# A change to a kernel

A Trainium2 kernel in Tile for eight cores. Each change is traced through the code before it is run; then its result is given, and at the end why.

## The inputs

From the reference program:

~~~python
kernel_name = 'mk_seq_postln_d1_jaxref_r8_f10af3'
~~~

The reference program's inputs, by name, type and shape, before any split over the cores:

~~~text
L0_attn_x: bfloat16 [4, 512, 128]
L0_attn_W_qkv: bfloat16 [384, 128]
L0_attn_W_out: bfloat16 [128, 128]
L0_ffn_gate_w: bfloat16 [64, 128]
L0_ffn_gate_bias: bfloat16 [64]
L0_ffn_Wg: bfloat16 [64, 88, 128]
L0_ffn_Wu: bfloat16 [64, 88, 128]
L0_ffn_Wd: bfloat16 [64, 128, 88]
L0_ffn_Sg: bfloat16 [176, 128]
L0_ffn_Su: bfloat16 [176, 128]
L0_ffn_Sd: bfloat16 [128, 176]
~~~

## The kernel

This version passes the check below.

~~~python
import numpy as np
import ml_dtypes
import concourse.bass as bass
from concourse import mybir
F32 = mybir.dt.float32
BF = mybir.dt.bfloat16
F16 = mybir.dt.float16
ACT = mybir.ActivationFunctionType
ALU = mybir.AluOpType
CORES = ("core_a", "core_b", "hbm")
SC = 0.0625
DEN_MIN = 1e-6 * (8.0 ** 0.5) * SC
def input_shard_spec():
    return {
        "L0_attn_x": (("core_a", "core_b"), None, None),
        "L0_ffn_Wg": (CORES, None, None),
        "L0_ffn_Wu": (CORES, None, None),
        "L0_ffn_Wd": (CORES, None, None),
        "L0_ffn_Sg": (CORES, None),
        "L0_ffn_Su": (CORES, None),
        "L0_ffn_Sd": (None, CORES),
    }
def _tables():
    p = np.arange(128)
    causal = (p[:, None] <= p[None, :]) * SC
    head = (p[:, None] // 8 == np.arange(16)[None, :]) * SC
    blk = np.repeat(head[:, :, None], 9, axis=2).reshape(128, 144)
    jm = (p[:, None] // 8 % 4 == np.arange(4)[None, :]).astype(np.float32)
    fl = np.tile(np.array([[0.0, 1.0]], np.float32), (128, 1))
    c32 = np.concatenate([jm, fl], axis=1).astype(np.float32)
    tab = np.concatenate([causal.astype(np.float16), blk.astype(np.float16),
                          np.ascontiguousarray(c32).view(np.float16)], axis=1)
    e2 = np.zeros((65, 8, 128))
    for c in range(8):
        for r in range(120):
            e2[8 * c + r % 8, c, r] = 1.0
        e2[64, c, 120:] = 1.0
    return np.ascontiguousarray(tab), e2.reshape(65, 1024).astype(ml_dtypes.bfloat16)
def kernel(tc, ins, outs):
    nc = tc.nc
    PE, DVE, ACTE, POOL, SP = nc.tensor, nc.vector, nc.scalar, nc.gpsimd, nc.sync
    ins = {k: v[tuple(slice(None) for _ in v.shape)] for k, v in ins.items()}
    out = outs[0][:, :, :]
    tab_np, e2_np = _tables()
    tab_d = nc.inline_tensor(tab_np, "ctab")
    e2_d = nc.inline_tensor(e2_np, "e2tab")
    x_d = ins["L0_attn_x"]
    from contextlib import ExitStack
    with ExitStack() as es:
        cst = es.enter_context(tc.sbuf_pool(name="cst", bufs=1))
        wk = es.enter_context(tc.sbuf_pool(name="wk", bufs=1))
        rot = es.enter_context(tc.sbuf_pool(name="rot", bufs=6))
        ps = es.enter_context(tc.psum_pool(name="ps", bufs=7))
        pacc = es.enter_context(tc.psum_pool(name="pacc", bufs=1))
        def bank(dt=F32):
            return ps.tile([128, 512 if dt == F32 else 1024], dt, name="bank", tag="bank")
        wA = wk.tile([128, 8, 1152], BF, name="wA")
        wB = wk.tile([128, 8, 1152], BF, name="wB")
        every = wk.tile([128, 8, 256], BF, name="every")
        cc = es.enter_context(tc.collective(replica_groups=[list(range(8))],
                                            shared_outs=[wA[:], wB[:], every[:]], sems=3))
        es.enter_context(tc.manual_schedule())
        def send(k, dst, src):
            n = cc.remote_dma_broadcast_einops(dst[:], src, remote_sem=cc.sems[k], repeat="R p f -> S p R f")
            cc.wait_inc(cc.sems[k], n, acquire=[dst[:]])
        xs = wk.tile([128, 4, 128], BF, name="xs")
        wq = wk.tile([128, 3, 128], BF, name="wq")
        natG = wk.tile([128, 768], BF, name="natG")
        natU = wk.tile([128, 768], BF, name="natU")
        natD = wk.tile([128, 768], BF, name="natD")
        tab = cst.tile([128, 284], F16, name="tab")
        wo = wk.tile([128, 128], BF, name="wo")
        gw = wk.tile([64, 128], BF, name="gw")
        gbias = cst.tile([128, 64], BF, name="gbias")
        e2 = cst.tile([65, 8, 128], BF, name="e2")
        SP.dma_start(out=xs[:], in_=x_d[0].rearrange("(c p) e -> p c e", p=128))
        ACTE.dma_start(out=wq[:], in_=ins["L0_attn_W_qkv"].rearrange("(s o) e -> o s e", o=128))
        DVE.memset(natG[96:128, :], 0.0)
        DVE.memset(natU[96:128, :], 0.0)
        DVE.memset(natD[:], 0.0)
        gu = []
        for nat, w, s in ((natG, "L0_ffn_Wg", "L0_ffn_Sg"), (natU, "L0_ffn_Wu", "L0_ffn_Su")):
            W = ins[w].rearrange("e i h -> e (i h)")
            S = ins[s].rearrange("i h -> (i h)")
            gu.append([(nat[0:112, :], W[:, 0:14 * 768].rearrange("e (i f) -> i e f", i=14)),
                       (nat[112:120, 0:512], W[:, 14 * 768:88 * 128]),
                       (nat[120:123, :], S[0:3 * 768].rearrange("(r f) -> r f", r=3)),
                       (nat[123:124, 0:512], S[3 * 768:22 * 128].rearrange("(r f) -> r f", r=1))])
        for k in range(4):
            SP.dma_start(out=gu[0][k][0], in_=gu[0][k][1])
            ACTE.dma_start(out=gu[1][k][0], in_=gu[1][k][1])
            if k == 0:
                SP.dma_start(out=tab[:], in_=tab_d[:, :])
        SP.dma_start(out=wo[:], in_=ins["L0_attn_W_out"])
        SP.dma_start(out=gw[:], in_=ins["L0_ffn_gate_w"])
        SP.dma_start(out=gbias[:], in_=ins["L0_ffn_gate_bias"].partition_broadcast(128))
        SP.dma_start(out=e2[:], in_=e2_d[:, :].rearrange("k (c r) -> k c r", c=8))
        ACTE.preload_act_table(ACT.Exp)
        idb = cst.tile([128, 128], BF, name="idb")
        idh = cst.tile([128, 128], F16, name="idh")
        idf = cst.tile([128, 128], F32, name="idf")
        neg = cst.tile([128, 128], BF, name="neg")
        def ident(t):
            POOL.memset(t[:], 0.0)
            POOL.affine_select(out=t[:], in_=t[:], compare_op=ALU.not_equal, fill=1.0,
                               base=0, pattern=[[-1, 128]], channel_multiplier=1)
        ident(idb)
        nD = natD[:].rearrange("h (e i) -> h e i", e=8)
        POOL.dma_start(out=nD[:, :, 0:88], in_=ins["L0_ffn_Wd"].rearrange("e h i -> h e i"))
        POOL.dma_start(out=nD[:, 0:3, 90:96], in_=ins["L0_ffn_Sd"][:, 0:18].rearrange("h (r t) -> h r t", t=6))
        POOL.dma_start(out=nD[:, 3, 90:94], in_=ins["L0_ffn_Sd"][:, 18:22])
        POOL.memset(neg[:], 0.0)
        POOL.affine_select(out=neg[:], in_=neg[:], compare_op=ALU.is_ge, fill=-1.0e30,
                           base=0, pattern=[[1, 128]], channel_multiplier=-1)
        POOL.tensor_copy(idh[:], idb[:])
        ident(idf)
        ones = cst.tile([1, 128], BF, name="ones")
        mone = cst.tile([128, 1], F32, name="mone")
        V = wk.tile([128, 4, 16, 9], F16, name="V")
        DVE.memset(ones[:], 1.0)
        DVE.memset(mone[:], -1.0)
        DVE.memset(V[:, :, :, 8:9], 1.0)
        one512 = ones[:].unsqueeze(1).to_broadcast([1, 4, 128])
        one256 = ones[:].unsqueeze(1).to_broadcast([1, 2, 128])
        half_pe = PE.partition_id() % 2
        half_dv = DVE.partition_id() % 2
        xT = wk.tile([128, 512], BF, name="xT")
        wqT = wk.tile([128, 384], BF, name="wqT")
        pb = bank(BF)
        for c in range(4):
            PE.transpose(pb[:, c * 128:(c + 1) * 128], xs[:, c, :], idb[:])
        DVE.tensor_copy(xT[:], pb[:, 0:512])
        pb = bank(BF)
        for c in range(3):
            PE.transpose(pb[:, c * 128:(c + 1) * 128], wq[:, c, :], idb[:])
        ACTE.copy(wqT[:], pb[:, 0:384])
        own = xT[:, bass.ds(half_pe * 256, 256)]
        pqk = bank()
        PE.matmul(pqk[:].rearrange("p (a b) -> p a b", b=128), lhsT=ones[:], rhs=one512, start=True, stop=False,
                  skip_group_check=True)
        PE.matmul(pqk[:, 0:256], lhsT=wqT[:, 0:128], rhs=own, start=False, stop=False, skip_group_check=True)
        PE.matmul(pqk[:, 256:512], lhsT=wqT[:, 128:256], rhs=own, start=False, stop=True, skip_group_check=True)
        qkT = wk.tile([128, 512], F16, name="qkT")
        eqk = wk.tile([128, 512], F32, name="eqk")
        ACTE.activation(eqk[:], pqk[:], ACT.Exp, bias=mone[:])
        DVE.scalar_tensor_tensor(qkT[:], eqk[:], 1.0, pqk[:], op0=ALU.min, op1=ALU.max)
        jm = tab[:, 272:280].bitcast(F32)
        fl = tab[:, 280:284].bitcast(F32)
        qx = wk.tile([128, 4, 256], F16, name="qx")
        for j in range(4):
            eng = DVE if j < 2 else POOL
            eng.tensor_scalar(qx[:, j, :], qkT[:, 0:256], jm[:, j:j + 1], None, op0=ALU.mult)
        K = wk.tile([128, 4, 128], F16, name="K")
        for g in (1, 0):
            pkv = bank()
            for c in range(2):
                if g == 0:
                    lt = xT[:, c * 128:(c + 1) * 128]
                else:
                    lt = xT[:, bass.ds(half_pe * 256 + c * 128, 128)]
                PE.matmul(pkv[:, c * 256:(c + 1) * 256], lhsT=lt, rhs=wqT[:, 128:384], start=(c == 0), stop=False,
                          skip_group_check=True)
                PE.matmul(pkv[:, c * 256:c * 256 + 128], lhsT=ones[:], rhs=ones[:],
                          start=False, stop=(c == 1), skip_group_check=True)
            pv = pkv[:].rearrange("p (c s d) -> p c s d", c=2, s=2)
            ek = rot.tile([128, 2, 128], F32, name="ek")
            ACTE.activation(ek[:], pv[:, :, 0, :], ACT.Exp, bias=mone[:])
            DVE.scalar_tensor_tensor(K[:, 2 * g:2 * g + 2, :], ek[:], 1.0, pv[:, :, 0, :], op0=ALU.min, op1=ALU.max)
            ACTE.copy(V[:, 2 * g:2 * g + 2, :, 0:8], pv[:, :, 1, :].rearrange("p c (h d) -> p c h d", h=16))
        ACTE.preload_act_table(ACT.Silu)
        mineA = wk.tile([128, 3, 384], BF, name="mineA")
        mineB = wk.tile([128, 3, 384], BF, name="mineB")
        def wtrans(w, nat):
            pb = bank(BF)
            for t in range(6):
                if w < 2:
                    src = nat[:, t * 128:(t + 1) * 128]
                else:
                    src = natP[:, t, :]
                PE.transpose(pb[:, t * 128:(t + 1) * 128], src, idb[:])
            return pb
        att = [wk.tile([128, 4, 4, 128], F16, name=f"att{c}") for c in range(2)]
        causal4 = tab[:, 0:128].unsqueeze(1).to_broadcast([128, 4, 128])
        neg4 = neg[:].unsqueeze(1).to_broadcast([128, 4, 128])
        def scores(c, r):
            on_act = r % 2 == 1
            pa = bank()
            pa3 = pa[:].rearrange("p (j l) -> p j l", j=4)
            if on_act:
                PE.matmul(pa3, lhsT=idb[:], rhs=neg4, start=True, stop=False)
            PE.matmul(pa3, lhsT=qkT[32 * r:32 * r + 32, 256 + c * 128:256 + (c + 1) * 128],
                      rhs=qx[32 * r:32 * r + 32, :, c * 128:(c + 1) * 128], start=not on_act, stop=True)
            if on_act:
                ACTE.activation(att[c][:, r], pa3, ACT.Relu, scale=SC)
            else:
                DVE.tensor_tensor(att[c][:, r], pa3, causal4, op=ALU.mult)
        natP = wk.tile([128, 6, 128], BF, name="natP")
        for a in (0, 3):
            POOL.tensor_copy(natP[:, a:a + 3, :].rearrange("h t (i e) -> h t i e", e=8),
                             natD[:].rearrange("h (e i t) -> h t i e", e=8, t=6)[:, a:a + 3])
        pG = wtrans(0, natG)
        ACTE.copy(mineA[:, 0], pG[:, 0:384])
        pU = wtrans(1, natU)
        ACTE.copy(mineA[:, 1], pU[:, 0:384])
        pD = wtrans(2, natD)
        ACTE.copy(mineA[:, 2], pD[:, 0:384])
        send(0, wA, mineA[:].rearrange("p w f -> p (w f)"))
        for r in range(4):
            scores(0, r)
        DVE.tensor_copy(mineB[:, 0], pG[:, 384:768])
        DVE.tensor_copy(mineB[:, 1], pU[:, 384:768])
        DVE.tensor_copy(mineB[:, 2], pD[:, 384:768])
        send(1, wB, mineB[:].rearrange("p w f -> p (w f)"))
        flag = cst.tile([128, 1], F32, name="flag")
        DVE.tensor_copy(flag[:], fl[:, bass.ds(half_dv, 1)])
        smask = cst.tile([128, 288], F16, name="smask")
        DVE.tensor_scalar(smask[:, 0:144], tab[:, 128:272], flag[:], None, op0=ALU.mult)
        DVE.tensor_copy(smask[:, 144:288], tab[:, 128:272])
        pS = bank()
        Vf = V[:].rearrange("p c h d -> p c (h d)")
        PE.matmul(pS[:, 0:144], lhsT=K[:, 0, :], rhs=Vf[:, 0, :], start=True, stop=False, skip_group_check=True)
        PE.matmul(pS[:, 0:144], lhsT=K[:, 1, :], rhs=Vf[:, 1, :], start=False, stop=False, skip_group_check=True)
        PE.matmul(pS[:, 144:288], lhsT=K[:, 2, :], rhs=Vf[:, 2, :], start=False, stop=True, skip_group_check=True)
        S = wk.tile([128, 288], F16, name="S")
        DVE.tensor_tensor(S[:], pS[:, 0:288], smask[:], op=ALU.mult)
        for r in range(4):
            scores(1, r)
        pb = bank(BF)
        PE.transpose(pb[:, 0:128], wo[:], idb[:])
        PE.transpose(pb[:, 128:192], gw[:], idb[0:64, 0:64])
        woT = wk.tile([128, 128], F16, name="woT")
        gwT = wk.tile([128, 64], F32, name="gwT")
        ACTE.copy(woT[:], pb[:, 0:128])
        ACTE.copy(gwT[:], pb[:, 128:192])
        pn = bank()
        for c in range(2):
            qc = qkT[:, c * 128:(c + 1) * 128]
            po = pn[:, c * 144:(c + 1) * 144]
            PE.matmul(po, lhsT=qc, rhs=S[:, 0:144], start=(c == 0), stop=False, skip_group_check=True)
            if c == 1:
                PE.matmul(po, lhsT=qc, rhs=S[:, 144:288], start=False, stop=False, skip_group_check=True)
            for h in range(16):
                PE.matmul(po[:, h * 9:(h + 1) * 9], lhsT=att[c][:, h // 4, h % 4, :], rhs=V[:, 2 + c, h, :],
                          start=False, stop=(h == 15 and c == 1), skip_group_check=True)
        pnv = pn[:, 0:288].rearrange("p (g d) -> p g d", d=9)
        rden = wk.tile([128, 32], F32, name="rden")
        DVE.tensor_scalar(rden[:], pnv[:, :, 8], DEN_MIN, None, op0=ALU.max)
        DVE.reciprocal(rden[:], rden[:])
        ao = wk.tile([128, 2, 128], F16, name="ao")
        DVE.tensor_tensor(ao[:].rearrange("p c (h d) -> p (c h) d", d=8), pnv[:, :, 0:8],
                          rden[:].unsqueeze(2).to_broadcast([128, 32, 8]), op=ALU.mult)
        pb = ps.tile([128, 1024], F16, name="bank16", tag="bank")
        for c in range(2):
            PE.transpose(pb[:, c * 128:(c + 1) * 128], ao[:, c, :], idh[:])
        aoT = wk.tile([128, 256], F16, name="aoT")
        DVE.tensor_copy(aoT[:], pb[:, 0:256])
        py = bank()
        for c in range(2):
            PE.matmul(py[:, c * 128:(c + 1) * 128], lhsT=aoT[:, c * 128:(c + 1) * 128], rhs=woT[:],
                      start=True, stop=True)
        mhalf = cst.tile([128, 2], F32, name="mhalf")
        POOL.memset(mhalf[:], -0.5)
        def layernorm(y, dst, nm):
            st = wk.tile([128, 2, 6], F32, name=nm + "st")
            mv = wk.tile([128, 2, 2], F32, name=nm + "mv")
            for c in range(2):
                DVE.bn_stats(st[:, c, :], y[c])
            for c in range(2):
                DVE.bn_aggr(mv[:, c, :], st[:, c, :])
            rs = wk.tile([128, 2], F32, name=nm + "rs")
            DVE.tensor_scalar(rs[:], mv[:, :, 1], 1e-5, None, op0=ALU.add)
            POOL.tensor_tensor(rs[:], rs[:], mhalf[:], op=ALU.pow)
            for c in range(2):
                DVE.tensor_scalar(dst[:, c, :], y[c], mv[:, c, 0:1], rs[:, c:c + 1],
                                  op0=ALU.subtract, op1=ALU.mult)
        y1 = wk.tile([128, 2, 128], F32, name="y1")
        DVE.tensor_tensor(y1[:], py[:, 0:256].rearrange("p (c e) -> p c e", c=2),
                          xs[:, bass.ds(half_dv * 2, 2), :], op=ALU.add)
        x1 = wk.tile([128, 2, 128], F32, name="x1")
        layernorm([y1[:, 0, :], y1[:, 1, :]], x1, "n1")
        pf = bank()
        for c in range(2):
            PE.transpose(pf[:, c * 128:(c + 1) * 128], x1[:, c, :], idf[:])
        xb = wk.tile([128, 256], BF, name="xb")
        xf = wk.tile([128, 256], F32, name="xf")
        ACTE.copy(xb[:], pf[:, 0:256])
        DVE.tensor_copy(xf[:], pf[:, 0:256])
        pO = pacc.tile([128, 256], F32, name="pO")
        pairs = []
        for buf in (wA, wB):
            tl = [(c, t) for c in range(8) for t in range(3)]
            for k in range(0, 24, 2):
                pairs.append((buf[:].rearrange("p c (w t r) -> p c w t r", w=3, t=3), tl[k:k + 2]))
        n = len(pairs)
        ms = wk.tile([128, n, 512], BF, name="ms")
        rwx = wk.tile([128, 8, 256], BF, name="rwx")
        gu_banks = {}
        def gu_mm(i):
            W, tl = pairs[i]
            pg, pu = bank(), bank()
            for w, pp in ((0, pg), (1, pu)):
                for k, (c, t) in enumerate(tl):
                    PE.matmul(pp[:, k * 256:(k + 1) * 256], lhsT=W[:, c, w, t, :], rhs=xb[:], start=True, stop=True)
            gu_banks[i] = (pg, pu)
        def act_part(i, evac):
            pg, pu = gu_banks[i]
            s = rot.tile([128, 512], BF, name="s")
            ACTE.activation(s[:], pg[:], ACT.Silu)
            u = pu
            if evac:
                u = rot.tile([128, 512], BF, name="u")
                ACTE.copy(u[:], pu[:])
            gu_banks[i] = (s, u)
        def mul_part(i, eng):
            s, u = gu_banks.pop(i)
            eng.tensor_tensor(ms[:, i, :], s[:], u[:], op=ALU.mult)
        hs = {}
        def hh_part(i, eng):
            W, tl = pairs[i]
            c0, c1 = tl[0][0], tl[1][0]
            hh = rot.tile([128, 2, 256], BF, name="hh")
            r2 = rwx[:, c0, :].unsqueeze(1).to_broadcast([128, 2, 256]) if c0 == c1 else rwx[:, c0:c1 + 1, :]
            eng.tensor_tensor(hh[:], ms[:, i, :].rearrange("p (k t) -> p k t", k=2), r2, op=ALU.mult)
            hs[i] = hh
        def down(i):
            W, tl = pairs[i]
            hh = hs.pop(i)
            for k, (c, t) in enumerate(tl):
                hv = hh[:, k, :].rearrange("p (t b) -> p b t", b=2)
                for b in range(2):
                    PE.matmul(pO[:, b * 128:(b + 1) * 128], lhsT=hv[:, b, :], rhs=W[:, c, 2, t, :],
                              start=False, stop=(i == n - 1 and k == 1 and b == 1), skip_group_check=True)
        pl = bank()
        sc = wk.tile([128, 2, 64], F32, name="sc")
        th = wk.tile([128, 2, 64], F32, name="th")
        gb2 = cst.tile([128, 64], F32, name="gb2")
        sf = wk.tile([128, 2, 64], F32, name="sf")
        m8 = wk.tile([128, 16, 8], F32, name="m8")
        gs = wk.tile([128, 2, 8], F32, name="gs")
        g8 = wk.tile([128, 2, 8], F32, name="g8")
        gr = wk.tile([128, 2, 8], F32, name="gr")
        mk = wk.tile([128, 2, 64], F32, name="mk")
        t8 = wk.tile([128, 2, 8], F32, name="t8")
        tr = wk.tile([128, 2, 64], F32, name="tr")
        sel = wk.tile([128, 2, 64], F32, name="sel")
        ws = wk.tile([128, 2], F32, name="ws")
        rw = wk.tile([128, 2, 64], BF, name="rw")
        rwT = wk.tile([65, 256], BF, name="rwT")
        POOL.memset(rwT[64:65, :], 1.0)
        sfg = sf[:].rearrange("p c (g e) -> p (c g) e", e=8)
        def r_router():
            for c in range(2):
                PE.matmul(pl[:, c * 64:(c + 1) * 64], lhsT=xf[:, c * 128:(c + 1) * 128], rhs=gwT[:],
                          start=True, stop=True)
            for b in range(2):
                PE.matmul(pO[:, b * 128:(b + 1) * 128], lhsT=xf[:].rearrange("p (t b) -> p b t", b=2)[:, b, :],
                          rhs=idf[:], start=(b == 0), stop=False, skip_group_check=True)
            ACTE.activation(th[:], pl[:, 0:128].rearrange("p (c e) -> p c e", c=2), ACT.Tanh, scale=0.5)
        def r0():
            DVE.tensor_scalar(sc[:], th[:], 0.5, 0.5, op0=ALU.mult, op1=ALU.add)
            DVE.tensor_tensor(sf[:], sc[:], gbias[:].unsqueeze(1).to_broadcast([128, 2, 64]), op=ALU.add)
        def r1():
            for g in range(16):
                DVE.max(out=m8[:, g, :], in_=sfg[:, g, :])
        def r2():
            DVE.tensor_tensor(gs[:].rearrange("p c g -> p (c g)"), m8[:, :, 0], m8[:, :, 1], op=ALU.add)
        def r3():
            for c in range(2):
                DVE.max(out=g8[:, c, :], in_=gs[:, c, :])
        def r4():
            DVE.memset(g8[:, :, 4:8], -3.0e38)
            for c in range(2):
                DVE.match_replace(out=gr[:, c, :], in_to_replace=g8[:, c, :], in_values=gs[:, c, :],
                                  imm_value=-1.0e38)
        def r5():
            DVE.scalar_tensor_tensor(mk[:].rearrange("p c (g e) -> p (c g) e", e=8),
                                     gr[:].rearrange("p c g -> p (c g)").unsqueeze(2).to_broadcast([128, 16, 8]),
                                     -1.0e38, sfg, op0=ALU.is_equal, op1=ALU.mult)
        def r6():
            for c in range(2):
                DVE.max(out=t8[:, c, :], in_=mk[:, c, :])
        def r7():
            for c in range(2):
                DVE.match_replace(out=tr[:, c, :], in_to_replace=t8[:, c, :], in_values=mk[:, c, :],
                                  imm_value=-1.0e38)
        def r8():
            for c in range(2):
                DVE.scalar_tensor_tensor(sel[:, c, :], tr[:, c, :], -1.0e38, sc[:, c, :], op0=ALU.is_equal,
                                         op1=ALU.mult, accum_out=ws[:, c:c + 1])
        def r9():
            DVE.tensor_scalar(ws[:], ws[:], 1e-20, None, op0=ALU.add)
        def r10():
            DVE.reciprocal(ws[:], ws[:])
        def r11():
            for c in range(2):
                DVE.tensor_scalar(rw[:, c, :], sel[:, c, :], ws[:, c:c + 1], 2.5, op0=ALU.mult, op1=ALU.mult)
        def r12():
            pb = bank(BF)
            for c in range(2):
                PE.transpose(pb[0:64, c * 128:(c + 1) * 128], rw[:, c, :], idb[:])
            DVE.tensor_copy(rwT[0:64, :], pb[0:64, 0:256])
        def r13(q):
            pe = bank()
            for k in range(2):
                PE.matmul(pe[:, k * 256:(k + 1) * 256], lhsT=e2[:, 2 * q + k, :], rhs=rwT[:], start=True, stop=True)
            (ACTE.copy if q % 2 else DVE.tensor_copy)(rwx[:, 2 * q:2 * q + 2, :].rearrange("p c t -> p (c t)"), pe[:])
        gu_mm(0)
        r_router()
        act_part(0, True)
        mul_part(0, POOL)
        r0()
        steps = [[r1, r2], [r3, r4], [r5, r6], [r7, r8], [r9, r10, r11]]
        for i in range(1, 6):
            gu_mm(i)
            act_part(i, True)
            mul_part(i, POOL)
            for f in steps[i - 1]:
                f()
        gu_mm(6)
        act_part(6, False)
        r12()
        gu_mm(7)
        act_part(7, False)
        mul_part(6, DVE)
        for q in range(4):
            r13(q)
        mul_part(7, DVE)
        done = 0
        for i in range(8, n):
            gu_mm(i)
            ev = i % 2 == 0
            act_part(i, ev)
            mul_part(i, DVE)
            for _ in range(2 if done + 2 < i else 1):
                if done < i - 1:
                    hh_part(done, POOL if done % 2 == 0 else DVE)
                    down(done)
                    done += 1
        while done < n:
            hh_part(done, DVE)
            down(done)
            done += 1
        fin = wk.tile([128, 2, 128], BF, name="fin")
        layernorm([pO[:, 0:128], pO[:, 128:256]], fin, "n2")
        send(2, every, fin[:].rearrange("p c e -> p (c e)"))
        of = out.rearrange("b t e -> (b t) e").rearrange("(r p b) e -> p r (b e)", r=8, b=2)
        SP.dma_start(out=of, in_=every[:])
~~~

## The check

Each version is built for the chip and then run in the instruction-level simulator with its race detector on. The run must end, and the outputs must be finite and agree with the reference within bounds. A version can fail by a data race, a semaphore race, a deadlock, NaN or inf, wrong values, a read of memory that it has not written, or a refusal by the build. The simulator fills memory that was never written with NaN and refuses most reads of bytes that still belong to an earlier tile. Tile gives a tile its slot at its first write; tiles of one tag take their slots in the order in which the code first writes them, while other ready work may be reordered; a deadlock over slots is found when the kernel is built.

## Change 1, to the kernel above

~~~diff
--- before.py
+++ after.py
@@ -54,11 +54,12 @@
         pacc = es.enter_context(tc.psum_pool(name="pacc", bufs=1))
         def bank(dt=F32):
             return ps.tile([128, 512 if dt == F32 else 1024], dt, name="bank", tag="bank")
-        wA = wk.tile([128, 8, 1152], BF, name="wA")
-        wB = wk.tile([128, 8, 1152], BF, name="wB")
+        wA = wk.tile([128, 8, 768], BF, name="wA")
+        wB = wk.tile([128, 8, 768], BF, name="wB")
+        wD = wk.tile([128, 8, 768], BF, name="wD")
         every = wk.tile([128, 8, 256], BF, name="every")
         cc = es.enter_context(tc.collective(replica_groups=[list(range(8))],
-                                            shared_outs=[wA[:], wB[:], every[:]], sems=3))
+                                            shared_outs=[wA[:], wD[:], wB[:], every[:]], sems=4))
         es.enter_context(tc.manual_schedule())
         def send(k, dst, src):
             n = cc.remote_dma_broadcast_einops(dst[:], src, remote_sem=cc.sems[k], repeat="R p f -> S p R f")
@@ -73,7 +74,7 @@
         gw = wk.tile([64, 128], BF, name="gw")
         gbias = cst.tile([128, 64], BF, name="gbias")
         e2 = cst.tile([65, 8, 128], BF, name="e2")
-        SP.dma_start(out=xs[:], in_=x_d[0].rearrange("(c p) e -> p c e", p=128))
+        SP.dma_start(out=xs[:], in_=x_d[0].rearrange("(p c) e -> p c e", p=128))
         ACTE.dma_start(out=wq[:], in_=ins["L0_attn_W_qkv"].rearrange("(s o) e -> o s e", o=128))
         DVE.memset(natG[96:128, :], 0.0)
         DVE.memset(natU[96:128, :], 0.0)
@@ -86,16 +87,21 @@
                        (nat[112:120, 0:512], W[:, 14 * 768:88 * 128]),
                        (nat[120:123, :], S[0:3 * 768].rearrange("(r f) -> r f", r=3)),
                        (nat[123:124, 0:512], S[3 * 768:22 * 128].rearrange("(r f) -> r f", r=1))])
-        for k in range(4):
-            SP.dma_start(out=gu[0][k][0], in_=gu[0][k][1])
-            ACTE.dma_start(out=gu[1][k][0], in_=gu[1][k][1])
-            if k == 0:
-                SP.dma_start(out=tab[:], in_=tab_d[:, :])
+        def ld(eng, w, k):
+            eng.dma_start(out=gu[w][k][0], in_=gu[w][k][1])
+        ld(ACTE, 1, 0)
+        ACTE.preload_act_table(ACT.Exp)
+        ld(SP, 0, 0)
+        SP.dma_start(out=tab[:], in_=tab_d[:, :])
+        ld(SP, 0, 1)
+        ld(SP, 1, 1)
+        for w in range(2):
+            for k in (2, 3):
+                ld(SP, w, k)
         SP.dma_start(out=wo[:], in_=ins["L0_attn_W_out"])
         SP.dma_start(out=gw[:], in_=ins["L0_ffn_gate_w"])
         SP.dma_start(out=gbias[:], in_=ins["L0_ffn_gate_bias"].partition_broadcast(128))
         SP.dma_start(out=e2[:], in_=e2_d[:, :].rearrange("k (c r) -> k c r", c=8))
-        ACTE.preload_act_table(ACT.Exp)
         idb = cst.tile([128, 128], BF, name="idb")
         idh = cst.tile([128, 128], F16, name="idh")
         idf = cst.tile([128, 128], F32, name="idf")
@@ -122,19 +128,21 @@
         DVE.memset(V[:, :, :, 8:9], 1.0)
         one512 = ones[:].unsqueeze(1).to_broadcast([1, 4, 128])
         one256 = ones[:].unsqueeze(1).to_broadcast([1, 2, 128])
-        half_pe = PE.partition_id() % 2
         half_dv = DVE.partition_id() % 2
-        xT = wk.tile([128, 512], BF, name="xT")
         wqT = wk.tile([128, 384], BF, name="wqT")
         pb = bank(BF)
         for c in range(4):
             PE.transpose(pb[:, c * 128:(c + 1) * 128], xs[:, c, :], idb[:])
-        DVE.tensor_copy(xT[:], pb[:, 0:512])
+        pbt = pb[:, 0:512].rearrange("p (c t) -> p t c", c=4)
+        xo = wk.tile([128, 256], BF, name="xo")
+        xp = wk.tile([128, 256], BF, name="xp")
+        DVE.tensor_copy(xo[:].rearrange("p (t c) -> p t c", c=4), pbt[:, bass.ds(half_dv * 64, 64), :])
+        DVE.tensor_copy(xp[:].rearrange("p (t c) -> p t c", c=4), pbt[:, 0:64, :])
         pb = bank(BF)
         for c in range(3):
             PE.transpose(pb[:, c * 128:(c + 1) * 128], wq[:, c, :], idb[:])
         ACTE.copy(wqT[:], pb[:, 0:384])
-        own = xT[:, bass.ds(half_pe * 256, 256)]
+        own = xo[:]
         pqk = bank()
         PE.matmul(pqk[:].rearrange("p (a b) -> p a b", b=128), lhsT=ones[:], rhs=one512, start=True, stop=False,
                   skip_group_check=True)
@@ -148,16 +156,15 @@
         fl = tab[:, 280:284].bitcast(F32)
         qx = wk.tile([128, 4, 256], F16, name="qx")
         for j in range(4):
-            eng = DVE if j < 2 else POOL
-            eng.tensor_scalar(qx[:, j, :], qkT[:, 0:256], jm[:, j:j + 1], None, op0=ALU.mult)
+            if j < 2:
+                DVE.tensor_scalar(qx[:, j, :], qkT[:, 0:256], jm[:, j:j + 1], None, op0=ALU.mult)
+            else:
+                ACTE.activation(qx[:, j, :], qkT[:, 0:256], ACT.Copy, scale=jm[:, j:j + 1])
         K = wk.tile([128, 4, 128], F16, name="K")
         for g in (1, 0):
             pkv = bank()
             for c in range(2):
-                if g == 0:
-                    lt = xT[:, c * 128:(c + 1) * 128]
-                else:
-                    lt = xT[:, bass.ds(half_pe * 256 + c * 128, 128)]
+                lt = (xp, xo)[g][:, c * 128:(c + 1) * 128]
                 PE.matmul(pkv[:, c * 256:(c + 1) * 256], lhsT=lt, rhs=wqT[:, 128:384], start=(c == 0), stop=False,
                           skip_group_check=True)
                 PE.matmul(pkv[:, c * 256:c * 256 + 128], lhsT=ones[:], rhs=ones[:],
@@ -167,9 +174,7 @@
             ACTE.activation(ek[:], pv[:, :, 0, :], ACT.Exp, bias=mone[:])
             DVE.scalar_tensor_tensor(K[:, 2 * g:2 * g + 2, :], ek[:], 1.0, pv[:, :, 0, :], op0=ALU.min, op1=ALU.max)
             ACTE.copy(V[:, 2 * g:2 * g + 2, :, 0:8], pv[:, :, 1, :].rearrange("p c (h d) -> p c h d", h=16))
-        ACTE.preload_act_table(ACT.Silu)
-        mineA = wk.tile([128, 3, 384], BF, name="mineA")
-        mineB = wk.tile([128, 3, 384], BF, name="mineB")
+        mines = [wk.tile([128, 768], BF, name=f"mine{k}") for k in range(3)]
         def wtrans(w, nat):
             pb = bank(BF)
             for t in range(6):
@@ -182,12 +187,15 @@
         att = [wk.tile([128, 4, 4, 128], F16, name=f"att{c}") for c in range(2)]
         causal4 = tab[:, 0:128].unsqueeze(1).to_broadcast([128, 4, 128])
         neg4 = neg[:].unsqueeze(1).to_broadcast([128, 4, 128])
+        sbanks = {}
+        def premask(c, r):
+            pa = bank()
+            PE.matmul(pa[:].rearrange("p (j l) -> p j l", j=4), lhsT=idb[:], rhs=neg4, start=True, stop=False)
+            sbanks[c, r] = pa
         def scores(c, r):
-            on_act = r % 2 == 1
-            pa = bank()
+            on_act = (c, r) in sbanks
+            pa = sbanks[c, r] if on_act else bank()
             pa3 = pa[:].rearrange("p (j l) -> p j l", j=4)
-            if on_act:
-                PE.matmul(pa3, lhsT=idb[:], rhs=neg4, start=True, stop=False)
             PE.matmul(pa3, lhsT=qkT[32 * r:32 * r + 32, 256 + c * 128:256 + (c + 1) * 128],
                       rhs=qx[32 * r:32 * r + 32, :, c * 128:(c + 1) * 128], start=not on_act, stop=True)
             if on_act:
@@ -198,19 +206,29 @@
         for a in (0, 3):
             POOL.tensor_copy(natP[:, a:a + 3, :].rearrange("h t (i e) -> h t i e", e=8),
                              natD[:].rearrange("h (e i t) -> h t i e", e=8, t=6)[:, a:a + 3])
+        premask(0, 1)
+        premask(0, 3)
         pG = wtrans(0, natG)
-        ACTE.copy(mineA[:, 0], pG[:, 0:384])
+        scores(0, 0)
+        scores(0, 1)
+        scores(0, 2)
+        scores(0, 3)
         pU = wtrans(1, natU)
-        ACTE.copy(mineA[:, 1], pU[:, 0:384])
+        ACTE.copy(mines[0][:, 0:384], pG[:, 0:384])
+        DVE.tensor_copy(mines[0][:, 384:768], pU[:, 0:384])
+        send(0, wA, mines[0][:])
+        premask(1, 1)
+        premask(1, 3)
+        scores(1, 0)
+        scores(1, 1)
         pD = wtrans(2, natD)
-        ACTE.copy(mineA[:, 2], pD[:, 0:384])
-        send(0, wA, mineA[:].rearrange("p w f -> p (w f)"))
-        for r in range(4):
-            scores(0, r)
-        DVE.tensor_copy(mineB[:, 0], pG[:, 384:768])
-        DVE.tensor_copy(mineB[:, 1], pU[:, 384:768])
-        DVE.tensor_copy(mineB[:, 2], pD[:, 384:768])
-        send(1, wB, mineB[:].rearrange("p w f -> p (w f)"))
+        DVE.tensor_copy(mines[1][:], pD[:, 0:768])
+        send(1, wD, mines[1][:])
+        scores(1, 2)
+        scores(1, 3)
+        ACTE.copy(mines[2][:, 0:384], pG[:, 384:768])
+        ACTE.copy(mines[2][:, 384:768], pU[:, 384:768])
+        send(2, wB, mines[2][:])
         flag = cst.tile([128, 1], F32, name="flag")
         DVE.tensor_copy(flag[:], fl[:, bass.ds(half_dv, 1)])
         smask = cst.tile([128, 288], F16, name="smask")
@@ -223,8 +241,6 @@
         PE.matmul(pS[:, 144:288], lhsT=K[:, 2, :], rhs=Vf[:, 2, :], start=False, stop=True, skip_group_check=True)
         S = wk.tile([128, 288], F16, name="S")
         DVE.tensor_tensor(S[:], pS[:, 0:288], smask[:], op=ALU.mult)
-        for r in range(4):
-            scores(1, r)
         pb = bank(BF)
         PE.transpose(pb[:, 0:128], wo[:], idb[:])
         PE.transpose(pb[:, 128:192], gw[:], idb[0:64, 0:64])
@@ -242,6 +258,11 @@
             for h in range(16):
                 PE.matmul(po[:, h * 9:(h + 1) * 9], lhsT=att[c][:, h // 4, h % 4, :], rhs=V[:, 2 + c, h, :],
                           start=False, stop=(h == 15 and c == 1), skip_group_check=True)
+        py = bank()
+        for c in range(2):
+            PE.matmul(py[:, c * 128:(c + 1) * 128], lhsT=xo[:, c * 128:(c + 1) * 128], rhs=idb[:],
+                      start=(c == 0), stop=False, skip_group_check=True)
+        ACTE.preload_act_table(ACT.Silu)
         pnv = pn[:, 0:288].rearrange("p (g d) -> p g d", d=9)
         rden = wk.tile([128, 32], F32, name="rden")
         DVE.tensor_scalar(rden[:], pnv[:, :, 8], DEN_MIN, None, op0=ALU.max)
@@ -254,10 +275,9 @@
             PE.transpose(pb[:, c * 128:(c + 1) * 128], ao[:, c, :], idh[:])
         aoT = wk.tile([128, 256], F16, name="aoT")
         DVE.tensor_copy(aoT[:], pb[:, 0:256])
-        py = bank()
         for c in range(2):
             PE.matmul(py[:, c * 128:(c + 1) * 128], lhsT=aoT[:, c * 128:(c + 1) * 128], rhs=woT[:],
-                      start=True, stop=True)
+                      start=False, stop=(c == 1), skip_group_check=True)
         mhalf = cst.tile([128, 2], F32, name="mhalf")
         POOL.memset(mhalf[:], -0.5)
         def layernorm(y, dst, nm):
@@ -273,11 +293,8 @@
             for c in range(2):
                 DVE.tensor_scalar(dst[:, c, :], y[c], mv[:, c, 0:1], rs[:, c:c + 1],
                                   op0=ALU.subtract, op1=ALU.mult)
-        y1 = wk.tile([128, 2, 128], F32, name="y1")
-        DVE.tensor_tensor(y1[:], py[:, 0:256].rearrange("p (c e) -> p c e", c=2),
-                          xs[:, bass.ds(half_dv * 2, 2), :], op=ALU.add)
         x1 = wk.tile([128, 2, 128], F32, name="x1")
-        layernorm([y1[:, 0, :], y1[:, 1, :]], x1, "n1")
+        layernorm([py[:, 0:128], py[:, 128:256]], x1, "n1")
         pf = bank()
         for c in range(2):
             PE.transpose(pf[:, c * 128:(c + 1) * 128], x1[:, c, :], idf[:])
@@ -290,13 +307,14 @@
         for buf in (wA, wB):
             tl = [(c, t) for c in range(8) for t in range(3)]
             for k in range(0, 24, 2):
-                pairs.append((buf[:].rearrange("p c (w t r) -> p c w t r", w=3, t=3), tl[k:k + 2]))
+                pairs.append((buf[:].rearrange("p c (w t r) -> p c w t r", w=2, t=3), tl[k:k + 2],
+                              0 if buf is wA else 3))
         n = len(pairs)
         ms = wk.tile([128, n, 512], BF, name="ms")
         rwx = wk.tile([128, 8, 256], BF, name="rwx")
         gu_banks = {}
         def gu_mm(i):
-            W, tl = pairs[i]
+            W, tl, tb = pairs[i]
             pg, pu = bank(), bank()
             for w, pp in ((0, pg), (1, pu)):
                 for k, (c, t) in enumerate(tl):
@@ -316,19 +334,19 @@
             eng.tensor_tensor(ms[:, i, :], s[:], u[:], op=ALU.mult)
         hs = {}
         def hh_part(i, eng):
-            W, tl = pairs[i]
+            W, tl, tb = pairs[i]
             c0, c1 = tl[0][0], tl[1][0]
             hh = rot.tile([128, 2, 256], BF, name="hh")
             r2 = rwx[:, c0, :].unsqueeze(1).to_broadcast([128, 2, 256]) if c0 == c1 else rwx[:, c0:c1 + 1, :]
             eng.tensor_tensor(hh[:], ms[:, i, :].rearrange("p (k t) -> p k t", k=2), r2, op=ALU.mult)
             hs[i] = hh
         def down(i):
-            W, tl = pairs[i]
+            W, tl, tb = pairs[i]
             hh = hs.pop(i)
             for k, (c, t) in enumerate(tl):
                 hv = hh[:, k, :].rearrange("p (t b) -> p b t", b=2)
                 for b in range(2):
-                    PE.matmul(pO[:, b * 128:(b + 1) * 128], lhsT=hv[:, b, :], rhs=W[:, c, 2, t, :],
+                    PE.matmul(pO[:, b * 128:(b + 1) * 128], lhsT=hv[:, b, :], rhs=wD[:, c, (tb + t) * 128:(tb + t + 1) * 128],
                               start=False, stop=(i == n - 1 and k == 1 and b == 1), skip_group_check=True)
         pl = bank()
         sc = wk.tile([128, 2, 64], F32, name="sc")
@@ -404,42 +422,48 @@
             for k in range(2):
                 PE.matmul(pe[:, k * 256:(k + 1) * 256], lhsT=e2[:, 2 * q + k, :], rhs=rwT[:], start=True, stop=True)
             (ACTE.copy if q % 2 else DVE.tensor_copy)(rwx[:, 2 * q:2 * q + 2, :].rearrange("p c t -> p (c t)"), pe[:])
+        EARLY = 9
         gu_mm(0)
         r_router()
         act_part(0, True)
         mul_part(0, POOL)
-        r0()
-        steps = [[r1, r2], [r3, r4], [r5, r6], [r7, r8], [r9, r10, r11]]
-        for i in range(1, 6):
+        steps = {1: [r0, r1], 2: [r2, r3, r4], 3: [r5, r6], 4: [r7, r8], 5: [r9, r10], 6: [r11]}
+        for i in range(1, EARLY):
             gu_mm(i)
-            act_part(i, True)
-            mul_part(i, POOL)
-            for f in steps[i - 1]:
+            if i == 7:
+                r12()
+            y = i < 6
+            act_part(i, y)
+            for f in steps.get(i, []):
                 f()
-        gu_mm(6)
-        act_part(6, False)
-        r12()
-        gu_mm(7)
-        act_part(7, False)
-        mul_part(6, DVE)
+            mul_part(i, POOL if y else DVE)
         for q in range(4):
             r13(q)
-        mul_part(7, DVE)
-        done = 0
-        for i in range(8, n):
+        done, sent = 0, 0
+        def hh_some(k):
+            nonlocal done
+            for _ in range(k):
+                if done < n:
+                    hh_part(done, POOL if done % 3 == 2 else DVE)
+                    done += 1
+        hh_some(1)
+        for i in range(EARLY, n):
             gu_mm(i)
-            ev = i % 2 == 0
-            act_part(i, ev)
+            while sent < done - 1:
+                down(sent)
+                sent += 1
+            act_part(i, i % 2 == 0)
+            hh_some(1)
             mul_part(i, DVE)
-            for _ in range(2 if done + 2 < i else 1):
-                if done < i - 1:
-                    hh_part(done, POOL if done % 2 == 0 else DVE)
-                    down(done)
-                    done += 1
+            hh_some(1 if i % 3 else 0)
         while done < n:
-            hh_part(done, DVE)
-            down(done)
-            done += 1
+            hh_some(2)
+            while sent < done - 1:
+                down(sent)
+                sent += 1
+        while sent < n:
+            down(sent)
+            sent += 1
         fin = wk.tile([128, 2, 128], BF, name="fin")
         layernorm([pO[:, 0:128], pO[:, 128:256]], fin, "n2")
         send(2, every, fin[:].rearrange("p c e -> p (c e)"))
~~~

### Trace

1. The hunks, in order.
 - `wA`, `wB` shrink to 768 columns; `wD` is new; `shared_outs` has four buffers; `sems=4`.
 - `xs` is loaded as `"(p c) e -> p c e"`.
 - Weight loads move to `ld`, mostly on SP; the Exp preload moves earlier.
 - `xT` and `half_pe` give way to `xo` and `xp`, read from PSUM by DVE.
 - `qx` columns 2 and 3 move from POOL to ACT.
 - `lt` comes from `xp` or `xo`.
 - `mineA`/`mineB` become `mines[0..2]`.
 - `premask` opens score banks early (tag `bank`, 7 slots); score and transpose order changes; three sends use `sems[0..2]`.
 - `py` opens early with the residual; `y1` goes.
 - `pairs` gains `tb`; `down` reads `wD`.
 - The main loop is rewritten around `EARLY`, `hh_some`, `done` and `sent`.

2. Tokens. Partition p, chunk c of `xs` now holds token 4p+c. After the transposes, column c*128+p of `pb` holds that token. `pbt` is `"p (c t) -> p t c"`, so element (t, c) is token 4t+c. `xo` takes t from `half_dv * 64` for 64 rows, which is 256 consecutive tokens from 256*half; `xp` takes 0 to 255. Both are stored as `"p (t c)"`, so they are in token order. A bf16 read of PSUM by VectorE at element alignment is allowed by the Trainium skill's PSUM page, and the offset is 0 or 128 bytes. The layout closes.

3. Loads. `gu[0][0..3]` go out as `ld(SP,0,0)`, `ld(SP,0,1)`, then k=2,3 for w=0. `gu[1][0]` goes on ACT, `gu[1][1]` and k=2,3 on SP. That is eight loads for eight entries, with the DVE memsets written before them. `tab` is loaded once. Nothing is missing.

4. ACT on `qx`. `ACTE.activation(qx[:, j, :], qkT[:, 0:256], ACT.Copy, scale=jm[:, j:j + 1])` reads SBUF and takes a `[128,1]` fp32 scale; the Trainium skill's ScalarE page allows a per-partition scale pointer. The values are the same product as before.

5. Bank slots. From `pG` the first writes run `pG`, s(0,0), s(0,2), `pU`, m(1,1), m(1,3), s(1,0), `pD`. `pG` stays live until `ACTE.copy(mines[2][:, 0:384], pG[:, 384:768])`. Could `pD`, seven tiles after `pG`, wait for the slot of `pG` for ever? Slots come from a free pool. When `pD` is written, the readers of s(0,0), s(0,2) and s(1,0) have all been issued, so other slots can be had; `pG`, `pU` and m(1,3) are the long-lived ones. No cycle follows.

6. Premask groups. `premask` writes a whole bank with `start=True, stop=False`; `scores` adds with `start=not on_act`, that is False. No other tile shares the bank while it is open, so no `first_mm` clears its bits. ACT Relu follows the second matmul. This closes.

7. `py`. The first matmul has `start=(c == 0)`; the c=1 write finds its bits cleared by that start and overwrites. The two `woT` matmuls then add, as the Trainium skill's PSUM page gives for a flagless matmul. `xo` transposed through `idb` gives token rows, so the residual is correct. `layernorm` reads `py[:, 0:128]` and `py[:, 128:256]`, one PSUM tensor input per instruction.

8. Weights. `mines[0]` holds G and U tiles 0 to 2, `mines[2]` tiles 3 to 5, `mines[1]` all six D tiles. The view `w=2, t=3` covers 6*128 = 768 columns. `down` reads `(tb + t) * 128` with tb 0 for `wA` and 3 for `wB`, at most 5*128+128 = 768. Indices agree.

9. Semaphores. `send(2, wB, mines[2][:])` uses `cc.sems[2]`. The last send is an unchanged line: `send(2, every, fin[:].rearrange("p c e -> p (c e)"))`, also `cc.sems[2]`, while `sems=4` makes a `sems[3]` that nothing uses. Can an increment for `every` meet a wait for `wB`? A fast core sends `every` after all `wB` data have reached itself; that says nothing of a slow core's `wB` arriving at a third core. The third core's wait on `sems[2]` could be filled partly by the fast core's `every`. That is a possible semaphore race, dependent on timing and on how `wait_inc` is checked, which is not printed.

10. The main loop. n is 2 buffers * 12 = 24 pairs, i runs 9 to 23. `hh_some(1)` before the loop handles index 0, done=1. Each trip calls `hh_some(1)` before `mul_part(i, DVE)` and `hh_some(1 if i % 3 else 0)` after it. The only guard is `if done < n`; the old guard `if done < i - 1` is gone. Can `hh_part` overtake `mul_part`?
 - i=9: index 1; done=2.
 - i=10: 2, 3; done=4.
 - i=11: 4, 5; done=6.
 - Each three trips add 5: done=7, 9, 11 after i=12, 13, 14; 12, 14, 16 after 15, 16, 17; 17, 19, 21 after 18, 19, 20.
 - i=20 itself: index 19 before `mul_part(20)`, index 20 after it. Still in order.
 - i=21: done=21, so the first `hh_some(1)` runs `hh_part(21)` before `mul_part(21, DVE)`.

11. `hh_part(21)` reads `ms[:, 21, :]`. Its sole writer is `eng.tensor_tensor(ms[:, i, :], s[:], u[:], op=ALU.mult)` in `mul_part(21)`, issued next. 21 % 3 is 0, so the engine is POOL for both: 21 % 3 == 2 is false, so DVE in fact. Program order puts the read first on DVE, and a dependency tracked by trace order makes the later write wait for the read. `ms` is written once per index, so these bytes were never written. At i=22 the same happens: index 22 before `mul_part(22)`, then index 23 before `mul_part(23)` at i=23.

12. Correction to step 11's wording: `hh_part(21, ...)` takes `DVE`, since `done % 3 == 2` is false for 21. The finding is unchanged.

13. Remaining places. The `hh` backlog is at most 3 against 6 slots in `rot`. `r12` follows `r11` at i=6. `mul_part` on POOL occurs only for i<6, where `u` is evacuated to SBUF. These close.

14. Weighing. The read of `ms[:, 21, :]` before its write happens on every schedule and on every core, before that core sends `every`. The shared `sems[2]` is a second fault, possible and met later. The unwritten bytes are NaN in the simulator. The forecast is a read of memory never written.

Verdict before the run: it reads memory that it has not written, or goes out of bounds (chance of passing: 3 in 100).

### Result

The version read memory that it had not written, or went out of bounds.

~~~text
concourse.bass_interp.WorkerFailure: Worker process crashed during simulation: 4 (exit code 1), 5 (exit code 1), 6 (exit code 1), 7 (exit code 1)
Worker 4 raised RuntimeError: Attempt to read data for sbuf tensor ms_382 (id: 57) accessed memory that's uninitialized
(The other workers' errors are in this exception's `raised`, and on stderr.)
~~~

## Trying a fix

Steps 10 to 12 found this fault. Worker 4's `ms_382` is `ms`, read by `hh_part(21)` ahead of `mul_part(21, DVE)`. Each `hh_some` call in the loop needs its own bound. Step 9's reuse of `cc.sems[2]` is mended too, with the idle `sems[3]`.

~~~diff
--- before.py
+++ after.py
@@ -454,7 +454,7 @@
                 sent += 1
             act_part(i, i % 2 == 0)
-            hh_some(1)
+            hh_some(1 if done < i else 0)
             mul_part(i, DVE)
-            hh_some(1 if i % 3 else 0)
+            hh_some(1 if i % 3 and done <= i else 0)
         while done < n:
             hh_some(2)
@@ -467,5 +467,5 @@
         fin = wk.tile([128, 2, 128], BF, name="fin")
         layernorm([pO[:, 0:128], pO[:, 128:256]], fin, "n2")
-        send(2, every, fin[:].rearrange("p c e -> p (c e)"))
+        send(3, every, fin[:].rearrange("p c e -> p (c e)"))
         of = out.rearrange("b t e -> (b t) e").rearrange("(r p b) e -> p r (b e)", r=8, b=2)
         SP.dma_start(out=of, in_=every[:])
~~~

At i=21 the first call is skipped; at i=22 indices 21 and 22 follow their writers, and at i=23 index 23 follows its own. `done` reaches 24, and the closing loop issues the last `down` calls. The `hh` backlog stays within 6 slots. `every` now counts on a semaphore apart from `wB`. A race or a value error behind the crash remains possible, but the traced layout and indices agree. Chance of passing: 88 in 100.

The patched version passed the check.

The run confirms that with both `hh_some` lines patched no unwritten `ms` bytes are read; the patched version was not run on a chip. The patch cures the order and, of the `hh_part` calls, delays only those for 21, 22 and 23, which ran before their writers. "Each `hh_some` call in the loop needs its own bound" is too strong. With `done < i` on the first call, `done` is at most i after it on every trip, so `done <= i` on the second call is always true and holds nothing back. One bound inside `hh_some`, raised after each `mul_part`, would also do. No run tested `send(3, every, ...)` alone, so that hunk is not proven by itself.

## Why change 1 failed

The rule comes from the check: memory must be written before it is read. Before the change the guard `if done < i - 1:` let `hh_part` take only indices behind `mul_part`, though by the count `range(2 if done + 2 < i else 1)` it was never false; `if done < n:` tests only the number of pairs. By the code a chip would be harmed too, since it would multiply leftover SBUF bytes into the output.

The trace in hindsight. Steps 10 and 11 decided it; the counts 7, 9, 11, then 12, 14, 16, then 17, 19, 21 recount correctly.

Step 11 is false in "the engine is POOL for both": `hh_part(21)` is on DVE, and `mul_part(21, DVE)` is too. The same sentence and step 12 correct it.

Step 9 left its doubt to how `wait_inc` is checked. `wait_inc` holds no engine by default, and the pushes for `wB` and `every` both add to `sems[2]`, with no order at a third core between a fast core's `every` and a slow core's `wB`. The doubt was sound: the detector reports a remote increment that nothing orders, whether it lands before or after the wait. The failing run stopped at `ms` and does not show that report. The patched version lacks this fault, since `every` has `sems[3]` to itself.

To carry over. When a loop's consumer gets its own counter, compare that counter with the producer's index on every trip, last ones included: a consumer adding 5 per three trips uses up its lag behind a producer adding 3, and overtakes it if the loop runs long enough, unless the guard names what has been written.
